# A layer of token mixing, state-space scan and top-two experts

A Trainium2 kernel in raw Bass, and a series of changes to it. Each change is traced through the code, then its result is given.

The kernel handles four units of 1024 rows (`UNITS` is 4, `UT` is 8 tiles of 128): attention-like mixing, PReLU, a centred norm, a state-space scan, a second norm, and two experts per row. The scalar, matmul and vector queues walk the same list of beats, and `due(name, m)` places step `name` of unit u at `unit_end(u)` plus a number from `BEAT`; the beats only fix each engine's own issue order, and semaphores order the engines against each other. Units 0 to 2 are routed: `count`, `place`, `give_slots`, `spread`, `owner_rows` and `owners` turn the choices into slot numbers and block owners, the GpSimd queue scatters rows to `slots_dram` and later gathers results, and unit 3 is computed densely. Expert work is cut into pieces that `expert_pieces_at` interleaves with the beats from beat 62 on. PSUM is shared tightly: the bank `turn` serves in turn the first norm, `count_bank`, `owner_bank` and `result_bank`.

## The inputs

The reference program's inputs, by name, type and shape:

~~~text
x: float32 [4, 1, 1024, 64]
L0_tok_d_gamma_batched: float32 [1024, 1024]
L0_tok_Wq: float32 [64, 64]
L0_tok_bq: float32 [64]
L0_tok_Wk: float32 [64, 64]
L0_tok_bk: float32 [64]
L0_tok_Wv: float32 [64, 64]
L0_tok_bv: float32 [64]
L0_tok_Wo: float32 [64, 64]
L0_tok_bo: float32 [64]
L0_tok_prelu_a: float32 []
L0_attn_Wx: float32 [64, 128]
L0_attn_bx: float32 [128]
L0_attn_Wbc: float32 [64, 256]
L0_attn_bbc: float32 [256]
L0_attn_Wd: float32 [64, 128]
L0_attn_bd: float32 [128]
L0_attn_Wy: float32 [128, 64]
L0_attn_by: float32 [64]
L0_ffn_gate_w: float32 [64, 16]
L0_ffn_gate_b: float32 [16]
L0_ffn_w1: float32 [16, 64, 128]
L0_ffn_w2: float32 [16, 64, 128]
L0_ffn_w3: float32 [16, 128, 64]
~~~

## The kernel

This version passes the check below. Parts that the changes do not touch are left out, as marked.

~~~python
from contextlib import ExitStack
import concourse.bass as bass
from concourse import mybir
F32 = mybir.dt.float32
BF16 = mybir.dt.bfloat16
I32 = mybir.dt.int32
ALU = mybir.AluOpType
ACT = mybir.ActivationFunctionType
AX_X = mybir.AxisListType.X
PE_ENGINE = mybir.EngineType.PE
SP_ENGINE = mybir.EngineType.SP
P = 128
NB, T, D = 4, 1024, 64
CH = 128
NE, HID = 16, 128
HALVES, UNITS = 2, 4
LAST = UNITS - 1
BH = NB // HALVES
CW = T // 2
JT = T // P
UT = BH * CW // P
TT = UT // BH
STEPS = JT
ALL_STEPS = UNITS * STEPS
DENSE_UNIT = 3
ROUTED_UNITS = (0, 1, 2)
PARTS = len(ROUTED_UNITS)
GB = 4
PAIRS = GB // 2
OWN = NE
OWN_GROUPS = OWN // GB
SHARED = 2 * UT
GROUPS = (OWN + SHARED) // GB
ROUTED = PARTS * GROUPS
def part_of(u):
    return ROUTED_UNITS.index(u)
def part_and_group(n):
    return divmod(n, GROUPS)
SHARED_NO = {n: i for i, n in enumerate(n for n in range(ROUTED) if part_and_group(n)[1] >= OWN_GROUPS)}
SHARED_AT = {i: n for n, i in SHARED_NO.items()}
DENSE = 2 * NE
ALL_GROUPS = ROUTED + DENSE
ALL_PAIRS = ALL_GROUPS // 2
EPS = 1e-5
LAST_TILES = 4
COMBINES = UT // LAST_TILES
D0, X0, B0, C0, SSMCOLS = 0, 128, 256, 384, 512
BK, BQ, BX, BB, BC, BD, PRELU, BO, BY, NVEC = 0, 1, 2, 3, 4, 5, 6, 7, 8, 9
NEG_A, NEG_BO, HALF_BD, NDER = 0, 1, 2, 3
VW, VB, VO, VCOLS = 0, 128, 256, 320
CG = P + 2 * NE
BEAT = {
    "relu": (1, 1), "sq1": (2, 2), "std1": (2, 4), "tanh_table": (6, 4), "turned": (4, 4), "tanh": (14, 6),
    "keep": (15, 11), "half": (21, 21), "sqrt_table": (14, 15), "sq2": (18, 18), "std2": (18, 18), "h": (20, 21),
    "center1": (2, 2), "turn": (5, 6), "d": (7, 7), "x": (8, 8), "b": (10, 12), "c": (12, 14), "out": (15, 16),
    "center2": (16, 17), "turn_h": (21, 19), "count": (24, 21), "owner_row": (28, 14), "prelu": (0, 0),
    "var1": (0, 3), "scale1": (5, 4), "xs": (9, 10), "bx": (11, 12), "scan0": (12, 14), "scan1": (12, 15),
    "read": (13, 15), "residual": (14, 15), "var2": (17, 18), "scale2": (18, 18), "rows2": (18, 1),
    "logits": (19, 18), "mark0": (19, 19), "one0": (22, 19), "mark1": (22, 20), "one1": (22, 21), "place": (26, 24),
    "slots": (26, 24), "spread": (26, 27), "owners": (31, 35), "weights": (24, 22), "dispatch": (4, 22),
}
ROUTING = ("count", "owner_row", "place", "slots", "spread", "owners")
DENSE_WORK = ("dispatch",)
MIX_LAG = 1
MIX_BUFS = 3
PV_LAG = 3
UB = 2 * STEPS
BEATS = UNITS * UB - 2 + PV_LAG + max(last for _, last in BEAT.values()) + 1
FIRST_PROJ_BEAT = 2
PROJ1_BEATS = {5: "V", 7: "K0", 8: "Q0", 9: "K1", 10: "Q1"}
GATE_W_BEAT = 12
SLOT_BUFS = 2
ACT_BUFS = 4
WEIGHTS_AFTER = (-2, -2, -2, -2, 1, 3, 3, 6, 7, 7, 8, 8)
GIVEN_PAIR = 6
FIRST_SPREAD = 8
X_PAIR = 4
FFN_BEAT = 62
FFN_RATES = (4, 4, 0, 1, 1, 0, 2, 1, 1, 0, 2, 0, 1, 0, 1, 0, 0, 0, 1, 2, 1, 2, 4, 0, 3, 0, 1)
POOL_ORDER = ("s0", "s1", "s2", "g0", "g1", "g2")
PIECES = 4
WEIGHT_BUFS = 8
RES_BUFS = 2
SPLIT = 3
LEAD = 2
DENSE_RUNS = (0, 0, 0, 32)
FIRST_TURN = 18
def items():
    order, e = [], 0
    for r, n in enumerate(DENSE_RUNS):
        order += [("dense", k) for k in range(e, e + n)]
        e += n
        if r < PARTS:
            order += [("routed", g) for g in range(r * GROUPS, (r + 1) * GROUPS)]
    return order
ITEMS = items()
ROUTED_POS = [ITEMS.index(("routed", g)) for g in range(ROUTED)]
DENSE_POS = [ITEMS.index(("dense", k)) for k in range(DENSE)]
COMBINE_AFTER = (11, 13, 15, 17, 21, 24)
WARM = 30
def unit_end(u):
    return UB * (u + 1) - 2 + PV_LAG
def due(name, m):
    units = ROUTED_UNITS if name in ROUTING else (DENSE_UNIT,) if name in DENSE_WORK else range(UNITS)
    return [u for u in units if m - unit_end(u) == BEAT[name][u == LAST]]
def scores_at(m):
    step = m // 2 if m % 4 == 2 else (m + 1) // 2
    return [step] if m % 4 in (2, 3) and 0 < step < ALL_STEPS else []
def pv_at(m):
    step = 2 * (m // 4 - 1) + m % 4
    return [step] if m % 4 < 2 and 0 <= step < ALL_STEPS else []
def piece_at(n):
    return n // PIECES - LEAD, n % PIECES
def expert_pieces_at(m):
    k = m - FFN_BEAT
    if not 0 <= k < len(FFN_RATES):
        return []
    first = sum(FFN_RATES[:k])
    return [piece_at(i) for i in range(first, first + FFN_RATES[k])]
def routed_pair(i):
    kind, g = ITEMS[2 * i] if 0 <= i < ALL_PAIRS else ("", 0)
    return g // 2 if kind == "routed" else None
END_AT = tuple(DENSE_POS[(c + 1) * NE - 1] // 2 + 1 for c in range(2))
TURN_AT = (max(END_AT[0] + 1, FIRST_TURN), END_AT[1])
ADD_AT = (TURN_AT[0] + 1, TURN_AT[1])
EARLY_PIECES = sum(len(expert_pieces_at(m)) for m in range(BEATS))
def out_order():
    order = []
    routed = [(u, m) for u in ROUTED_UNITS for m in range(COMBINES)]
    for n in range(ALL_PAIRS + 2):
        order += [part for part, at in zip(routed, COMBINE_AFTER) if at == n]
        if n in ADD_AT:
            order.append((DENSE_UNIT, ADD_AT.index(n)))
    return order
OUT_ORDER = out_order()
def build_layer(nc, xT, dgT, wqk, vecs, wssm, wgate, rows, wvo, wy, w12, w3, out):
    with ExitStack() as ctx:
        def sb(name, shape, dt=F32):
            return ctx.enter_context(nc.sbuf_tensor(name, shape, dt))
        def sem(name):
            return ctx.enter_context(nc.semaphore(name))
        slots_dram = [nc.dram_tensor(f"slots{r}", [GROUPS * GB * P, D], F32).ap() for r in range(PARTS)]
        results_dram = [nc.dram_tensor(f"results{r}", [GROUPS * GB * P, D], F32).ap() for r in range(PARTS)]
# ... lines 144 to 186 left out
        zeros = sb("zeros", [P, 256])
        logits = sb("logits", [P, UT, NE])
        best = sb("best", [P, 2, UT])
        top = sb("top", [P, 2, UT, NE])
# ... lines 191 to 204 left out
        weight = sb("weight", [P, UNITS, UT, 2])
        slots = sb("slots", [P, SLOT_BUFS, 2 * GB, D])
        slots_t = sb("slots_t", [P, 2, 2 * PAIRS, P])
        silu = sb("silu", [P, 2, 2, PAIRS * P])
# ... lines 209 to 211 left out
        nT2 = sb("nT2", [P, CW])
        dispatch = sb("dispatch", [P, 2, UT, NE])
        pick = xs[:, 0, :].bitcast(BF16).rearrange("p (e m) -> p e m", e=NE)
        spare_xs = xs[:, 1, :].bitcast(BF16)
# ... lines 216 to 220 left out
        ring = ctx.enter_context(nc.psum_tensor("ring", [P, 4, CW], F32))
        acc = ctx.enter_context(nc.psum_tensor("acc", [P, CW], F32))
        side = ctx.enter_context(nc.psum_tensor("side", [P, 2, CW], F32))
        turn = ctx.enter_context(nc.psum_tensor("turn", [P, CW], F32))
# ... lines 225 to 249 left out
        slot_done, owner_done = sem("slot_done"), sem("owner_done")
        spread_done, owner_row = sem("spread_done"), sem("owner_row")
        diff_done, half_done = sem("diff_done"), sem("half_done")
        raw_taken, scale_done = sem("raw_taken"), sem("scale_done")
        scattered = [sem(f"scattered{i}") for i in range(PARTS)]
        ld_slots = [sem(f"ld_slots{i}") for i in range(SLOT_BUFS)]
        sturned, sin_done = sem("sturned"), sem("sin_done")
        hid_done, silu_done, act_done = sem("hid_done"), sem("silu_done"), sem("act_done")
        res_done, res_read = sem("res_done"), sem("res_read")
        stored = [sem(f"stored{i}") for i in range(RES_BUFS)]
        gathered = [sem(f"gathered{i}") for i in range(PARTS * COMBINES)]
        x_turned, nT2_done = sem("x_turned"), sem("nT2_done")
        pieces_zeroed, pick_done = sem("pieces_zeroed"), sem("pick_done")
# ... lines 263 to 269 left out
        def unit_of(u):
            return u // 2, u % 2
        def load_of_dg(th, j):
            return ld_dg[4 * th + j // 2]
        def rows_b(b):
            return slice(b * D, (b + 1) * D)
        def slots_bank(i):
            return ring[:, i, :] if i < 2 else acc[:, :]
        result_bank = turn[:, :]
        sum_bank = side[:, 0, 0:CW // 2]
        x_bank = side[:, 0, :]
        given_bank = side[:, 1, :]
        def spread_bank(e):
            if e % 2 == 1:
                return side[:, 1, :]
            return side[:, 0, :] if e < NE // 2 else acc[:, :]
        def turned_sum(c):
            return side[:, 1, 0:GB * D]
        def cg_tiles():
            return side[:, :, 0:2 * CG].rearrange("p k (t c) -> p k t c", c=CG)
        def count_bank(u):
            return turn[:, 0:(UT + 1) * NE]
        def owner_bank(u):
            return turn[0:1, CW - SHARED:CW]
        def own_expert(block):
            return NE - 1 - block
        def hidden_banks(n):
            return ring[:, 2 * (n % 2):2 * (n % 2) + 2, :]
        def tiles(bank):
            return bank.rearrange("p (i d) -> p i d", d=D)
        KQ_ORDER = ("K0", "Q0", "K1", "Q1")
        def kq_bank(hh, name):
            if hh == 0:
                return side[:, 0 if name[0] == "K" else 1, :]
            return {"K0": turn[:, :], "Q0": side[:, 0, :], "K1": side[:, 1, :], "Q1": turn[:, :]}[name]
        def v_bank(hh, c):
            return (turn[:, :], acc[:, :])[c] if hh == 0 else side[:, c, :]
        def kq_part(hh, name):
            c = int(name[1])
            return kq[:, hh, 0 if name[0] == "K" else 1, c * CW:(c + 1) * CW]
        @block.sync
        def _(sp):
            def load_x(hh, c):
                sp.dma_start(xs[:, hh, c * CW:(c + 1) * CW],
                             xT[hh * BH:(hh + 1) * BH, :, c * CW:(c + 1) * CW].rearrange("b d t -> (b d) t")
                             ).then_inc(ld_x[hh][c], 16)
            def load_dg(th, jj):
                sp.dma_start(dg[:, th, 2 * jj:2 * jj + 2, :],
                             dgT[2 * jj * P:(2 * jj + 2) * P, th * CW:(th + 1) * CW]
                             .rearrange("(a p) t -> p a t", p=P)).then_inc(ld_dg[4 * th + jj], 16)
# ... lines 320 to 340 left out
            def load_slots(i):
                r, g = part_and_group(2 * i)
                if g == 0:
                    sp.wait_ge(scattered[r], 16 * 2 * UT)
                if i >= SLOT_BUFS:
                    sp.wait_ge(sturned, i - SLOT_BUFS + 1)
                sp.dma_start(slots[:, i % SLOT_BUFS, :, :],
                             slots_dram[r][g * GB * P:(g + 2) * GB * P, :]
                             .rearrange("(n p) c -> p n c", p=P)).then_inc(ld_slots[i % SLOT_BUFS], 16)
# ... lines 350 to 376 left out
            for u, m in OUT_ORDER:
                if u == DENSE_UNIT:
                    sp.wait_ge(summed, m + 1)
                else:
                    done += 1
                    sp.wait_ge(combined, done)
# ... lines 383 to 386 left out
        def _(pool):
            n = [0]
            def link(ins):
                n[0] += 1
                ins.then_inc(consts_pool, 1)
                pool.wait_ge(consts_pool, n[0])
# ... lines 393 to 401 left out
            link(pool.memset(center_m[D:P, D:P], -1.0 / D))
            link(pool.tensor_tensor(center_m[:, :], center_m[:, :], ident[:, :], ALU.add))
            link(pool.affine_select(out=before[:, :], in_=ones[:, :], compare_op=ALU.is_gt, fill=0.0,
                                    base=0, pattern=[[1, P]], channel_multiplier=-1))
            link(pool.memset(eps[:, :], EPS))
            link(pool.memset(ones16[:, :], 1.0))
            link(pool.memset(first_slot[:, :], 0.0))
            link(pool.memset(chosen[:, UT, :], 0.0))
            link(pool.iota(iota_i[:, :], [[-1, NE]], NE, 0))
            link(pool.tensor_copy(rank_of[:, :], iota_i[:, :]))
            link(pool.iota(iota_i[:, :], [[P, NE]], 0, P))
            pool.tensor_copy(block_at[:, :], iota_i[0:SHARED, :]).then_inc(consts, 1)
            pool.wait_ge(kq_proj, 4 * HALVES)
            pool.wait_ge(v_proj, 2 * HALVES)
            pool.memset(pieces[:, :, :, :], 0.0).then_inc(pieces_zeroed, 1)
            link(pool.tensor_copy(ident_b[:, :], ident[:, :]))
            link(pool.memset(pick[:, :, :], 1.0))
            for b in range(BH):
                half = pick[:, :, rows_b(b)]
                link(pool.affine_select(out=half, in_=half, compare_op=ALU.is_ge, fill=0.0,
                                        base=-D * b, pattern=[[-SPLIT, NE], [0, D]], channel_multiplier=1))
                link(pool.affine_select(out=half, in_=half, compare_op=ALU.is_ge, fill=0.0,
                                        base=D * b + SPLIT - 1, pattern=[[SPLIT, NE], [0, D]], channel_multiplier=-1))
            pool.nop().then_inc(pick_done, 1)
            def scatter(u):
                r = part_of(u)
                pool.wait_ge(zeroed, 16 * PARTS)
                pool.wait_ge(norm_done[1], u + 1)
                pool.wait_ge(slot_done, r + 1)
                for i in range(UT):
                    for k in range(2):
                        pool.indirect_dma_start(
                            out=slots_dram[r], out_offset=bass.IndirectOffsetOnAxis(ap=slot_i[:, r, k, i:i + 1], axis=0),
                            in_=n2[:, u % 2, i, :], in_offset=None).then_inc(scattered[r], 16)
            def gather(u):
                r = part_of(u)
                for i in range(RES_BUFS):
                    pool.wait_ge(stored[i], 16 * ((r + 1) * GROUPS // 2 // RES_BUFS))
                for i in range(UT):
                    for k in range(2):
                        pool.indirect_dma_start(
                            out=back_v[:, r, i, k, :], out_offset=None, in_=results_dram[r],
                            in_offset=bass.IndirectOffsetOnAxis(ap=slot_i[:, r, k, i:i + 1], axis=0)
                        ).then_inc(gathered[r * COMBINES + i // LAST_TILES], 16)
            for name in POOL_ORDER:
                u = int(name[1])
                if name[0] == "s":
                    scatter(u)
                else:
                    gather(u)
        @block.scalar
        def _(s):
            def take_kq(hh, name):
                n = 4 * hh + KQ_ORDER.index(name)
                s.wait_ge(kq_proj, n + 1)
                col = BK if name[0] == "K" else BQ
                s.activation(kq_part(hh, name), kq_bank(hh, name), ACT.Identity, bias=vec[:, col:col + 1]).then_inc(kq_done, 1)
            def relus(u):
                s.wait_ge(pv_done, (u + 1) * STEPS)
                if u >= 1:
                    s.wait_ge(c_done, u)
                if u >= 2:
                    s.wait_ge(h2_done, u - 1)
                s.activation(hT[:, u % 2, :], acc[:, :], ACT.Relu, bias=vec[:, BO:BO + 1]).then_inc(relu_done, 1)
                s.activation(relu_neg[:, :], acc[:, :], ACT.Relu, scale=-1.0, bias=der[:, NEG_BO:NEG_BO + 1]).then_inc(relu_done, 1)
            def norm_squares(which, u):
                s.wait_ge(cen_done[which], u + 1)
                if which == 0 and u >= 1:
                    s.wait_ge(var_done[1], u)
                if which == 1:
# ... lines 472 to 474 left out
                rows_ = (turn[:, :], n2[:, u % 2].rearrange("p i d -> p (i d)"))[which]
                if u == LAST:
                    s.activation(squares[:, :, :].rearrange("p i d -> p (i d)"), rows_, ACT.Square).then_inc(squared[which], 1)
                    return
                for i in range(UT):
                    last = s.activation(squares[:, i, :], rows_[:, i * D:(i + 1) * D], ACT.Square, accum_out=stats[:, which, 0, i:i + 1])
                last.then_inc(var_done[which], 1)
            def take_raw(u):
                s.wait_ge(cen_done[1], u + 1)
                if u >= 2:
                    s.wait_ge(scattered[part_of(u - 2)], 16 * 2 * UT)
                s.activation(n2[:, u % 2].rearrange("p (k t b) d -> p k t (b d)", k=2, b=BH), cg_tiles()[:, :, :, 0:P],
                             ACT.Copy).then_inc(raw_taken, 1)
            def norm_std(which, u):
                s.wait_ge(var_done[which], u + 1)
                s.activation(stats[:, which, 1, :], stats[:, which, 0, :], ACT.Sqrt, scale=1.0 / D,
                             bias=eps[:, 0:1]).then_inc(std_done[which], 1)
            def scale_rows(u):
                s.wait_ge(scale_done, u + 1)
                s.wait_ge(raw_taken, u + 1)
                for i in range(UT):
                    last = s.activation(n2[:, u % 2, i, :], n2[:, u % 2, i, :], ACT.Copy, scale=stats[:, 1, 2, i:i + 1])
                last.then_inc(norm_done[1], 1)
            def load_table(u, n, func):
                s.activation(spare[:, 4 * u + n:4 * u + n + 1], eps[:, :], func)
            def take_turned(u):
                s.wait_ge(turned, u + 1)
                s.activation(nT[:, :], turn[:, :], ACT.Copy).then_inc(nT_done, 1)
# ... lines 503 to 510 left out
            def take_keep(u):
                s.activation(keep[:, :, :], tnh[:, :, :], ACT.Copy, scale=-0.5, bias=0.5).then_inc(keep_done, 1)
            def take_h(u):
                s.wait_ge(h2_done, u + 1)
                s.activation(h[:, u].rearrange("p i d -> p (i d)"), side[:, 1, :], ACT.Copy).then_inc(h_done, 1)
            def take_x(u):
                s.wait_ge(x_turned, 1)
                s.activation(nT2[:, :], x_bank, ACT.Copy).then_inc(nT2_done, 1)
            def take_given():
                s.wait_ge(given_turned, 1)
                s.activation(given_t[:, :], given_bank, ACT.Copy).then_inc(given_done, 1)
            def take_sum(c):
                s.wait_ge(res_done, DENSE_POS[(c + 1) * NE - 1] + 1)
                s.activation(sum_t[:, c, :], sum_bank, ACT.Copy).then_inc(sum_done, 1)
            def half_tanhs(u):
                s.wait_ge(diff_done, u + 1)
                s.activation(half_tanh[:, u], diff[:, u], ACT.Tanh, scale=0.5).then_inc(half_done, 1)
            def take_slots(i):
                s.wait_ge(sturned, i + 1)
                if i >= 2:
                    s.wait_ge(hid_done, ROUTED_POS[2 * (i - 2) + 1] + 1)
                s.activation(slots_t[:, i % 2].rearrange("p n c -> p (n c)"), slots_bank(i), ACT.Copy).then_inc(sin_done, 1)
            def silus(n):
                s.wait_ge(hid_done, n + 1)
                if n >= 2:
                    s.wait_ge(act_done, n - 1)
                s.activation(silu[:, n % 2], hidden_banks(n)[:, :, 0:PAIRS * P], ACT.Silu).then_inc(silu_done, 1)
# ... lines 538 to 546 left out
            def expert_piece(i, piece):
                if piece == 0 and routed_pair(i + 1) is not None:
                    take_slots(routed_pair(i + 1))
                if piece in (1, 2) and 0 <= i < ALL_PAIRS:
                    silus(2 * i + piece - 1)
                if piece == 1 and i == X_PAIR:
                    take_x(DENSE_UNIT)
                if piece == 1 and i == GIVEN_PAIR:
                    take_given()
                if piece == 3:
                    if routed_pair(i - 1) is not None:
                        take_result(routed_pair(i - 1))
                    if i in END_AT:
                        take_sum(END_AT.index(i))
# ... lines 561 to 569 left out
            for m in range(BEATS):
# ... lines 571 to 587 left out
                for u in due("rows2", m):
                    if u < LAST:
                        scale_rows(u)
                for u in due("tanh_table", m):
# ... lines 592 to 607 left out
        def _(pe):
            def warm_up(n):
                for i in range(n):
                    pe.matmul(ring[:, 0, 0:P], ones[:, :], ones[:, :], start=True, stop=True)
            def project_kq(hh, name):
# ... lines 613 to 615 left out
                if hh == 0 and c == 1:
                    pe.wait_ge(kq_done, 1 if name == "K1" else 2)
                if hh == 1 and name == "K0":
                    pe.wait_ge(v_done, 1)
# ... lines 620 to 623 left out
                pe.wait_ge(ld_x[hh][c], 16)
                w0 = 0 if name[0] == "K" else P
                pe.matmul(kq_bank(hh, name), wqk_sb[:, w0:w0 + P], xs[:, hh, c * CW:(c + 1) * CW],
                          start=True, stop=True).then_inc(kq_proj, 1)
            def project_v(hh, c):
                pe.wait_ge(wv_done, 2 if c == 0 else 3)
                if hh == 1:
                    pe.wait_ge(kq_done, 4)
# ... lines 632 to 666 left out
            def center1(u):
                pe.wait_ge(prelu_done, u + 1)
                if u == 0:
                    pe.wait_ge(kq_done, 8)
                else:
                    pe.wait_ge(nT_done, u)
                if u >= 2:
# ... lines 674 to 685 left out
            def product(col, done):
                for b in range(BH):
                    mm = pe.matmul(side[:, b, :], wssm_sb[rows_b(b), col:col + CH], nT[rows_b(b), :], start=True, stop=True)
                mm.then_inc(done, 1)
            def product_d(u):
                pe.wait_ge(nT_done, u + 1)
                if u == 0:
                    pe.wait_ge(ld_small, 64)
                    pe.wait_ge(kq_done, 8)
                    pe.wait_ge(gate_w_done, 1)
                else:
                    pe.wait_ge(logits_done, u)
                    pe.wait_ge(h_done, u)
                product(D0, d_done)
            def product_x(u):
                pe.wait_ge(tanh_done, u + 1)
                product(X0, x_done)
            def product_b(u):
                pe.wait_ge(xs_done, u + 1)
                product(B0, b_done)
            def product_c(u):
                pe.wait_ge(bx_done, u + 1)
                product(C0, c_done)
            def ssm_out(u):
                pe.wait_ge(read_done, u + 1)
                for b in range(BH):
                    mm = pe.matmul(side[rows_b(b), 0, :], wy_sb[:, :], read[:, b, :], start=True, stop=True)
                mm.then_inc(wy_done, 1)
            def center2(u):
                pe.wait_ge(hT2_done, u + 1)
                for t in range(TT):
                    mm = pe.matmul(side[:, t // 2, t % 2 * CG:(t % 2 + 1) * CG], hT[:, u % 2, t * P:(t + 1) * P], cg[:, :],
                                   start=True, stop=True)
                mm.then_inc(cen_done[1], 1)
            def turn_h(u):
                pe.wait_ge(raw_taken, u + 1)
                pe.wait_ge(logits_done, u + 1)
                for t in range(TT):
                    mm = pe.transpose(side[:, 1, t * P:(t + 1) * P], hT[:, u % 2, t * P:(t + 1) * P], ident[:, :])
                mm.then_inc(h2_done, 1)
            def count(u):
                r = part_of(u)
                pe.wait_ge(chosen_done, r + 1)
# ... lines 729 to 741 left out
            def owner_rows(u):
# ... lines 743 to 748 left out
                pe.matmul(owner_bank(u), owner_col[0:SHARED, :], ident[0:SHARED, 0:SHARED],
                          start=True, stop=True).then_inc(owner_row, 1)
            owner = {}
            turn_free = [(nT_done, UNITS)]
# ... lines 753 to 862 left out
            def expert_piece(i, piece):
                if piece in (0, 1) and 0 <= i < ALL_PAIRS:
                    p = 2 * i + piece
                    if ITEMS[p][0] == "routed":
                        for q in range(PAIRS):
                            hidden(p, q)
                    else:
                        hidden_dense(p)
                if piece == 0 and i == X_PAIR:
                    turn_x(DENSE_UNIT)
                if piece == 0 and i == GIVEN_PAIR:
                    turn_given()
                if piece in (0, 1) and 0 <= 2 * (i - FIRST_SPREAD) < NE:
                    spread_gate(2 * (i - FIRST_SPREAD) + piece)
                if piece == 2 and 1 <= i <= ALL_PAIRS:
                    for p in (2 * i - 2, 2 * i - 1):
                        (result if ITEMS[p][0] == "routed" else result_dense)(p)
                if piece == 3:
                    if routed_pair(i + 2) is not None:
                        turn_slots(routed_pair(i + 2))
                    if i in TURN_AT:
                        turn_sum(TURN_AT.index(i))
# ... lines 885 to 893 left out
            for m in range(BEATS):
# ... lines 895 to 903 left out
                if m in PROJ1_BEATS:
                    if PROJ1_BEATS[m] == "V":
                        project_v(1, 0)
                        project_v(1, 1)
                    else:
                        project_kq(1, PROJ1_BEATS[m])
                if m == GATE_W_BEAT:
                    pe.wait_ge(ld_small, 64)
                    pe.wait_ge(kq_done, 6)
                    pe.matmul(side[:, 0, 0:2 * NE], center_m[:, :], wgate_sb[:, :], start=True, stop=True).then_inc(cg_done, 1)
                for u in due("count", m):
                    count(u)
                for u in due("owner_row", m):
                    owner_rows(u)
                for u in due("center2", m):
                    center2(u)
                for u in due("turn_h", m):
                    turn_h(u)
                for u in due("center1", m):
                    center1(u)
# ... lines 924 to 940 left out
        def _(dve):
            steps = [0]
            def link(ins):
                steps[0] += 1
                ins.then_inc(dve_step, 1)
                dve.wait_ge(dve_step, steps[0])
            def row_of(r, n):
                return r[:, :].unsqueeze(1).broadcast_to([P, n, r.shape[1]])
            def take_v(hh, c):
                dve.wait_ge(v_proj, 2 * hh + c + 1)
                dve.tensor_tensor(v[:, hh, c * JT // 2:(c + 1) * JT // 2].rearrange("p j b d -> p (j b) d"),
                                  tiles(v_bank(hh, c)), row_of(row_v, JT), ALU.add).then_inc(v_done, 1)
            def mix(step):
# ... lines 954 to 960 left out
                dve.tensor_tensor(mixed[:, step % MIX_BUFS], ring[:, r:r + 2, :],
                                  dg[:, u % 2, j, :].unsqueeze(1).broadcast_to([P, BH, CW]), ALU.mult).then_inc(mixed_done, 1)
            def prelu(u):
                dve.wait_ge(relu_done, 2 * u + 2)
                dve.scalar_tensor_tensor(out=hT[:, u % 2, :], in0=relu_neg[:, :], scalar=der[:, NEG_A:NEG_A + 1],
                                         in1=hT[:, u % 2, :], op0=ALU.mult, op1=ALU.add).then_inc(prelu_done, 1)
            def norm_var(which, u):
                dve.wait_ge(squared[which], 1)
                dve.tensor_reduce(stats[:, which, 0, :], squares[:, :, :], AX_X, ALU.add).then_inc(var_done[which], 1)
            def norm_scale(which, u):
                dve.wait_ge(std_done[which], u + 1)
                if which == 1:
                    if u >= 1:
                        dve.wait_ge(norm_done[1], u)
                    dve.reciprocal(stats[:, 1, 2, :], stats[:, 1, 1, :]).then_inc(scale_done, 1)
                    if u == LAST:
                        dve.wait_ge(scale_done, u + 1)
                        dve.wait_ge(raw_taken, u + 1)
# ... lines 979 to 996 left out
            def ssm_scan(u, b):
                dve.wait_ge(bx_done, u + 1)
                dve.wait_ge(keep_done, u + 1)
                if u >= 2:
                    dve.wait_ge(read_done, u - 1)
                start = 0.0 if u % 2 == 0 else state[:, b, 0, CW - 1:CW]
                dve.tensor_tensor_scan(state[:, b, u % 2, :], keep[:, b, :], drive[:, b, :], start,
                                       ALU.mult, ALU.add).then_inc(scan_done, 1)
            def ssm_read(u):
                dve.wait_ge(c_done, u + 1)
                dve.wait_ge(scan_done, 2 * u + 2)
                dve.scalar_tensor_tensor(out=read[:, :, :], in0=side[:, :, :], scalar=vec[:, BC:BC + 1],
                                         in1=state[:, :, u % 2, :], op0=ALU.add, op1=ALU.mult).then_inc(read_done, 1)
            def residual(u):
                dve.wait_ge(wy_done, u + 1)
                dve.scalar_tensor_tensor(out=hT[:, u % 2, :], in0=side[:, 0, :], scalar=vec[:, BY:BY + 1], in1=hT[:, u % 2, :],
                                         op0=ALU.add, op1=ALU.add).then_inc(hT2_done, 1)
            def take_logits(u):
                dve.wait_ge(cen_done[1], u + 1)
                dve.wait_ge(scale_done, u + 1)
                for k in range(2):
                    i = slice(k * UT // 2, (k + 1) * UT // 2)
                    raw = cg_tiles()[:, k, :, P:CG].rearrange("p t (b e) -> p t b e", b=BH)
                    scale = stats[:, 1, 2, i].rearrange("p (t b) -> p t b", b=BH).unsqueeze(3).broadcast_to([P, UT // 4, BH, NE])
                    link(dve.tensor_tensor(logits[:, i, :].rearrange("p (t b) e -> p t b e", b=BH), raw, scale, ALU.mult))
                dve.tensor_tensor(logits[:, :, :], logits[:, :, :], row_of(row, UT), ALU.add).then_inc(logits_done, 1)
            full = [P, UT, NE]
            def choose_marks(u, k):
                if k == 0:
                    dve.wait_ge(logits_done, u + 1)
                link(dve.tensor_reduce(best[:, k], logits[:, :, :], AX_X, ALU.max))
                link(dve.tensor_tensor(mark[:, :, :], logits[:, :, :], best[:, k].unsqueeze(2).broadcast_to(full), ALU.is_equal))
                link(dve.tensor_tensor(mark[:, :, :], mark[:, :, :], rank_of[:, :].unsqueeze(1).broadcast_to(full), ALU.mult))
            def choose_one(u, k):
                link(dve.tensor_reduce(r_b[:, k], mark[:, :, :], AX_X, ALU.max))
                link(dve.tensor_tensor(top[:, k], mark[:, :, :], r_b[:, k].unsqueeze(2).broadcast_to(full), ALU.is_equal))
                if k == 0:
                    link(dve.scalar_tensor_tensor(out=logits[:, :, :], in0=top[:, 0], scalar=-3e38, in1=logits[:, :, :],
                                                  op0=ALU.mult, op1=ALU.add))
                    return
# ... lines 1037 to 1040 left out
                dve.tensor_tensor(diff[:, u], best[:, 0], best[:, 1], ALU.subtract).then_inc(diff_done, 1)
            def place(u):
                n = UT * NE
                dve.wait_ge(count_done, part_of(u) + 1)
                ranks = count_bank(u)[:, 0:n].rearrange("p (i e) -> p i e", e=NE)
                link(dve.tensor_scalar(n_int[:, :], count_bank(u)[:, n:n + NE], 1.0, float(P - 1), ALU.max, ALU.add))
                link(dve.tensor_scalar(n_int[:, :], n_int[:, :], -P, None, ALU.bitwise_and))
                link(dve.tensor_tensor_scan(first_slot[:, 1:NE], ones16[:, 1:NE], n_int[:, 0:NE - 1], 0.0, ALU.mult, ALU.add))
                link(dve.scalar_tensor_tensor(out=slot[:, :, :], in0=ranks, scalar=float(P),
                                              in1=first_slot[:, :].unsqueeze(1).broadcast_to(full), op0=ALU.is_ge, op1=ALU.mult))
                dve.scalar_tensor_tensor(out=slot[:, :, :], in0=ranks, scalar=-float(P), in1=slot[:, :, :],
                                         op0=ALU.add, op1=ALU.add).then_inc(count_read, 1)
            def give_slots(u):
                r = part_of(u)
                dve.wait_ge(count_read, r + 1)
                link(dve.tensor_tensor(found[:, :, :, :], top[:, :, :, :],
                                       slot[:, :, :].unsqueeze(1).broadcast_to([P, 2, UT, NE]), ALU.mult))
                link(dve.tensor_reduce(slot_f[:, :, :], found[:, :, :, :], AX_X, ALU.add))
                dve.scalar_tensor_tensor(out=slot_i[:, r], in0=r_b[:, :, :], scalar=float(P), in1=slot_f[:, :, :],
                                         op0=ALU.mult, op1=ALU.add).then_inc(slot_done, 1)
            def spread(u):
                r = part_of(u)
                link(dve.tensor_tensor(is_past[:, :], first_slot[0:SHARED, :], block_at[:, :], ALU.is_le))
                if r >= 1:
                    dve.wait_ge(owner_row, r)
                dve.tensor_reduce(owner_col[:, :], is_past[:, :], AX_X, ALU.add).then_inc(spread_done, 1)
            def owners(u):
                r = part_of(u)
                dve.wait_ge(owner_row, r + 1)
                of_part = owner_i[:, r * SHARED:(r + 1) * SHARED]
                link(dve.tensor_scalar(of_part, owner_bank(u), -1.0, None, ALU.add))
                dve.tensor_scalar(of_part, of_part, NE - 1, None, ALU.bitwise_and).then_inc(owner_done, 1)
            def weights(u):
                dve.wait_ge(half_done, u + 1)
                for k in range(2):
                    link(dve.tensor_scalar(weight[:, u, :, k], half_tanh[:, u], 0.5 - k, 0.5, ALU.mult, ALU.add))
# ... lines 1077 to 1082 left out
            def dispatches(u):
                for k in range(2):
                    link(dve.tensor_tensor(dispatch[:, k], top[:, k], weight[:, u, :, k].unsqueeze(2).broadcast_to(full), ALU.mult))
                link(dve.tensor_tensor(dispatch[:, 0], dispatch[:, 0], dispatch[:, 1], ALU.add))
                dve.wait_ge(pieces_zeroed, 1)
                rest, left = (dispatch[:, k].rearrange("p (t b) e -> p t b e", b=BH) for k in range(2))
                high, mid, low = (pieces[:, :, :, n:SPLIT * NE:SPLIT] for n in range(SPLIT))
                link(dve.tensor_copy(high, rest))
# ... lines 1091 to 1103 left out
            def expert_piece(i, piece):
                if piece in (0, 1) and 0 <= 2 * (i - FIRST_SPREAD) < NE:
                    weigh(2 * (i - FIRST_SPREAD) + piece)
                if piece in (2, 3) and 0 <= i < ALL_PAIRS:
                    gated(2 * i + piece - 2)
                if piece == 1:
                    for c, at in enumerate(COMBINE_AFTER):
                        if at == i:
                            combine(*divmod(c, COMBINES))
                if piece == 3 and i in ADD_AT:
                    add_sum(ADD_AT.index(i))
            def combine(r, m):
                u = ROUTED_UNITS[r]
                i = slice(m * LAST_TILES, (m + 1) * LAST_TILES)
                dve.wait_ge(gathered[r * COMBINES + m], 16 * 2 * LAST_TILES)
                dve.wait_ge(h_done, u + 1)
                got = back_v[:, r, i]
                link(dve.tensor_tensor(got, got, weight[:, u, i, :].unsqueeze(3).broadcast_to([P, LAST_TILES, 2, D]), ALU.mult))
                link(dve.tensor_tensor(h[:, u, i], h[:, u, i], got[:, :, 0, :], ALU.add))
                dve.tensor_tensor(h[:, u, i], h[:, u, i], got[:, :, 1, :], ALU.add).then_inc(combined, 1)
            dve.wait_ge(ld_vec, 16)
            link(dve.tensor_scalar(der[:, NEG_A:NEG_BO + 1], vec[:, PRELU:BO + 1], -1.0, None, ALU.mult))
            dve.tensor_scalar(der[:, HALF_BD:HALF_BD + 1], vec[:, BD:BD + 1], 0.5, None, ALU.mult).then_inc(der_done, 1)
            dve.wait_ge(der_done, 1)
            dve.wait_ge(wvo_done, 1)
            dve.wait_ge(consts_pool, 3)
            dve.tensor_copy(wv[0:D, 0:D], acc[0:D, 0:D]).then_inc(wv_done, 1)
            dve.tensor_copy(wv[D:P, D:P], acc[D:P, 0:D]).then_inc(wv_done, 1)
            dve.tensor_copy(row_v[:, :], acc[:, D:2 * D]).then_inc(wv_done, 1)
            dve.wait_ge(wv_done, 3)
            take_v(0, 0)
            dve.wait_ge(consts, 1)
            for m in range(BEATS):
                if m >= MIX_LAG and (m - MIX_LAG) % 2 == 0 and m - MIX_LAG < 2 * ALL_STEPS:
                    mix((m - MIX_LAG) // 2)
                if m == FIRST_PROJ_BEAT:
                    take_v(0, 1)
                if m in PROJ1_BEATS and PROJ1_BEATS[m] == "V":
                    take_v(1, 0)
                    take_v(1, 1)
                if m == GATE_W_BEAT:
                    dve.wait_ge(cg_done, 1)
                    dve.tensor_copy(gate_w[:, :], side[:, 0, 0:2 * NE]).then_inc(gate_w_done, 1)
                for u in due("place", m):
                    place(u)
                for u in due("slots", m):
                    give_slots(u)
                for u in due("spread", m):
                    spread(u)
                for u in due("owners", m):
                    owners(u)
                for u in due("weights", m):
                    weights(u)
                for u in due("dispatch", m):
                    dispatches(u)
                if LAST in due("var2", m):
                    norm_var(1, LAST)
                for u in due("scale2", m):
                    norm_scale(1, u)
                for u in due("logits", m):
                    take_logits(u)
                for k in range(2):
                    for u in due(f"mark{k}", m):
                        choose_marks(u, k)
                    for u in due(f"one{k}", m):
                        choose_one(u, k)
                for u in due("prelu", m):
                    prelu(u)
                if LAST in due("var1", m):
                    norm_var(0, LAST)
                for u in due("scale1", m):
                    norm_scale(0, u)
                for u in due("xs", m):
                    ssm_xs(u)
                for u in due("bx", m):
                    ssm_bx(u)
                for b in range(BH):
                    for u in due(f"scan{b}", m):
                        ssm_scan(u, b)
                for u in due("read", m):
                    ssm_read(u)
                for u in due("residual", m):
                    residual(u)
                for n, piece in expert_pieces_at(m):
                    expert_piece(n, piece)
            for piece_no in range(EARLY_PIECES, (LEAD + ALL_PAIRS + 2) * PIECES):
                expert_piece(*piece_at(piece_no))
def kernel(**inputs):
    import numpy as np
    import concourse.bacc as bacc
    from concourse.bass_utils import run_bass_kernel_spmd as run
    def a(name):
        return np.asarray(inputs[name])
    def both(m):
        return np.concatenate([m, m], axis=0)
    def diagonal(m):
        z = np.zeros_like(m)
        return np.concatenate([np.concatenate([m, z], axis=1), np.concatenate([z, m], axis=1)], axis=0)
    wbc, bbc = a("L0_attn_Wbc"), a("L0_attn_bbc")
    n = wbc.shape[1] // 2
    wqk = np.concatenate([diagonal(a("L0_tok_Wk")), diagonal(a("L0_tok_Wq"))], axis=1)
    wssm = both(np.concatenate([a("L0_attn_Wd"), a("L0_attn_Wx"), wbc[:, :n], wbc[:, n:]], axis=1))
    vecs = np.stack([both(a("L0_tok_bk")), both(a("L0_tok_bq")), a("L0_attn_bx"), bbc[:n], bbc[n:], a("L0_attn_bd"),
                     np.broadcast_to(a("L0_tok_prelu_a"), (P,)), both(a("L0_tok_bo")), both(a("L0_attn_by"))], axis=1)
    wv_t = a("L0_tok_Wv").T
    wvo = np.concatenate([wv_t, wv_t, np.broadcast_to(a("L0_tok_bv")[:, None], (D, P)), a("L0_tok_Wo")], axis=1)
    w12 = np.concatenate([a("L0_ffn_w1"), a("L0_ffn_w2")], axis=2).reshape(NE * D, 2 * HID)
    arrays = {
        "xT": a("x").reshape(NB, T, D).transpose(0, 2, 1),
        "dgT": a("L0_tok_d_gamma_batched").T,
        "wqk": wqk, "vecs": vecs, "wssm": wssm, "wgate": diagonal(a("L0_ffn_gate_w")),
        "rows": np.broadcast_to(a("L0_ffn_gate_b"), (P, NE)),
        "wvo": wvo, "wy": a("L0_attn_Wy"), "w12": w12,
        "w3": a("L0_ffn_w3").transpose(1, 0, 2).reshape(HID, -1),
# ... lines 1218 to 1220 left out
    args = [nc.dram_tensor(k, m.shape, mybir.dt.from_np(m.dtype), kind="ExternalInput").ap() for k, m in arrays.items()]
    out = nc.dram_tensor("out", (NB, T, D), F32, kind="ExternalOutput").ap()
# ... lines 1223 to 1226 left out
~~~

## The check

Each version is built for the chip and then run in the instruction-level simulator with its race detector on. The run must end, and the outputs must be finite and agree with the reference within bounds. A version can fail by a data race (a PSUM bank conflict among them), a semaphore race, a deadlock, NaN or inf, wrong values, a read of memory that it has not written, or a refusal by the build. The simulator fills memory that was never written with NaN and refuses most reads of bytes that still belong to an earlier tile.

## Change 1, to the kernel above

~~~diff
--- before.py
+++ after.py
@@ -53,11 +53,11 @@
     "relu": (1, 1), "sq1": (2, 2), "std1": (2, 4), "tanh_table": (6, 4), "turned": (4, 4), "tanh": (14, 6),
     "keep": (15, 11), "half": (21, 21), "sqrt_table": (14, 15), "sq2": (18, 18), "std2": (18, 18), "h": (20, 21),
     "center1": (2, 2), "turn": (5, 6), "d": (7, 7), "x": (8, 8), "b": (10, 12), "c": (12, 14), "out": (15, 16),
-    "center2": (16, 17), "turn_h": (21, 19), "count": (24, 21), "owner_row": (28, 14), "prelu": (0, 0),
+    "center2": (16, 17), "turn_h": (21, 19), "count": (24, 24), "owner_row": (30, 28), "prelu": (0, 0),
     "var1": (0, 3), "scale1": (5, 4), "xs": (9, 10), "bx": (11, 12), "scan0": (12, 14), "scan1": (12, 15),
     "read": (13, 15), "residual": (14, 15), "var2": (17, 18), "scale2": (18, 18), "rows2": (18, 1),
-    "logits": (19, 18), "mark0": (19, 19), "one0": (22, 19), "mark1": (22, 20), "one1": (22, 21), "place": (26, 24),
-    "slots": (26, 24), "spread": (26, 27), "owners": (31, 35), "weights": (24, 22), "dispatch": (4, 22),
+    "logits": (19, 18), "mark0": (19, 19), "one0": (22, 19), "mark1": (22, 20), "one1": (22, 21), "place": (27, 26),
+    "slots": (28, 26), "spread": (28, 26), "owners": (33, 31), "weights": (24, 22), "dispatch": (4, 22),
 }
 ROUTING = ("count", "owner_row", "place", "slots", "spread", "owners")
 DENSE_WORK = ("dispatch",)
@@ -102,7 +102,8 @@
     return UB * (u + 1) - 2 + PV_LAG
 def due(name, m):
     units = ROUTED_UNITS if name in ROUTING else (DENSE_UNIT,) if name in DENSE_WORK else range(UNITS)
-    return [u for u in units if m - unit_end(u) == BEAT[name][u == LAST]]
+    last = ROUTED_UNITS[-1] if name in ROUTING else LAST
+    return [u for u in units if m - unit_end(u) == BEAT[name][u == last]]
 def scores_at(m):
     step = m // 2 if m % 4 == 2 else (m + 1) // 2
     return [step] if m % 4 in (2, 3) and 0 < step < ALL_STEPS else []
@@ -438,6 +439,8 @@
                 for i in range(RES_BUFS):
                     pool.wait_ge(stored[i], 16 * ((r + 1) * GROUPS // 2 // RES_BUFS))
                 for i in range(UT):
+                    if i == UT // 2:
+                        pool.wait_ge(gathered[r * COMBINES], 16 * UT)
                     for k in range(2):
                         pool.indirect_dma_start(
                             out=back_v[:, r, i, k, :], out_offset=None, in_=results_dram[r],
@@ -1144,12 +1147,6 @@
                 if m == GATE_W_BEAT:
                     dve.wait_ge(cg_done, 1)
                     dve.tensor_copy(gate_w[:, :], side[:, 0, 0:2 * NE]).then_inc(gate_w_done, 1)
-                for u in due("place", m):
-                    place(u)
-                for u in due("slots", m):
-                    give_slots(u)
-                for u in due("spread", m):
-                    spread(u)
                 for u in due("owners", m):
                     owners(u)
                 for u in due("weights", m):
@@ -1184,6 +1181,12 @@
                     ssm_read(u)
                 for u in due("residual", m):
                     residual(u)
+                for u in due("place", m):
+                    place(u)
+                for u in due("slots", m):
+                    give_slots(u)
+                for u in due("spread", m):
+                    spread(u)
                 for n, piece in expert_pieces_at(m):
                     expert_piece(n, piece)
             for piece_no in range(EARLY_PIECES, (LEAD + ALL_PAIRS + 2) * PIECES):
~~~

The change retimes the routing steps by last routed unit, runs `place`, `give_slots` and `spread` later in the beat while `owners` stays early, and adds a mid-loop wait in `gather`. Two things are to be checked: whether the DMAs issued before that wait bring `gathered[r * COMBINES]` to `16 * UT`, and whether `owners` for each unit comes after the `spread` that its `owner_row` depends on.

Before `i == UT // 2` the loop in `gather` has issued i = 0 to 3 with two k each, eight DMAs. All add to `gathered[r * COMBINES + i // LAST_TILES]`, where i // 4 is 0, and 8 x 16 = 128 = `16 * UT`. The indices 0, 2 and 4 belong to one part each. The `stored` waits stand before the loop, so the eight DMAs land without any later instruction, and the wait is met.

`spread` falls in beats 45, 61 and 75, `owner_row` in 47, 63 and 77, `owners` in 50, 66 and 80, so each `owners` follows its own `spread` and the `owner_row` between them. `place` (44, 60, 75) follows `count` (41, 57, 73). In beat 80 `owners(2)` is issued ahead of `residual(3)`, which needs `ssm_out(3)` of beat 81. The results of beat 80 write `turn`, where `owner_bank` lies, and need `owners(2)`; that needs only matmul work up to beat 77. The matmul queue passes to beat 81 and `residual(3)` gets its `wy_done`.

Verdict: it passes the check.

Result: the version passed the check.

## Change 2, on top of change 1

~~~diff
--- before.py
+++ after.py
@@ -430,6 +430,8 @@
                 pool.wait_ge(norm_done[1], u + 1)
                 pool.wait_ge(slot_done, r + 1)
                 for i in range(UT):
+                    if i == UT // 2:
+                        pool.wait_ge(scattered[r], 16 * UT)
                     for k in range(2):
                         pool.indirect_dma_start(
                             out=slots_dram[r], out_offset=bass.IndirectOffsetOnAxis(ap=slot_i[:, r, k, i:i + 1], axis=0),
@@ -439,8 +441,6 @@
                 for i in range(RES_BUFS):
                     pool.wait_ge(stored[i], 16 * ((r + 1) * GROUPS // 2 // RES_BUFS))
                 for i in range(UT):
-                    if i == UT // 2:
-                        pool.wait_ge(gathered[r * COMBINES], 16 * UT)
                     for k in range(2):
                         pool.indirect_dma_start(
                             out=back_v[:, r, i, k, :], out_offset=None, in_=results_dram[r],
~~~

The change removes the halfway wait on `gathered[r * COMBINES]` from `gather` and adds a halfway wait on `scattered[r]` to `scatter`. Two things are to be checked: whether the first half of the scatter DMAs alone brings `scattered[r]` to `16 * UT`, and whether `combine` reads `back_v` only after its own `gathered` semaphore shows that all of its gathers have landed.

`scatter` issues two DMAs for each i, and i = 0 to 3 come before the wait. That is eight DMAs of 16, 128 in all, and `16 * UT` is 128 as well. `scattered[r]` takes increments from part r alone. `zeroed`, `norm_done[1]` and `slot_done` are awaited ahead of the loop, and the Trainium skill's page on DMA says that DMA engines do not wait on semaphores themselves, so the eight land without any instruction behind the wait. The first half alone meets it, and `load_slots` still asks for the full `16 * 2 * UT`, 256.

`combine(r, m)` reads `back_v[:, r, i]` for tiles 4m to 4m + 3. Those tiles are filled by eight gathers, four values of i with two k, all on `gathered[r * COMBINES + m]`, since `i // LAST_TILES` is m there and nowhere else. Its wait is `16 * 2 * LAST_TILES` = 128, exactly their sum. The removed wait only spaced the two halves of the issue, and the second half writes other tiles on another semaphore. Every read of `back_v` stays behind its own data.

Verdict: it passes the check.

Result: the version passed the check.

## Change 3, on top of change 2

~~~diff
--- before.py
+++ after.py
@@ -430,8 +430,6 @@
                 pool.wait_ge(norm_done[1], u + 1)
                 pool.wait_ge(slot_done, r + 1)
                 for i in range(UT):
-                    if i == UT // 2:
-                        pool.wait_ge(scattered[r], 16 * UT)
                     for k in range(2):
                         pool.indirect_dma_start(
                             out=slots_dram[r], out_offset=bass.IndirectOffsetOnAxis(ap=slot_i[:, r, k, i:i + 1], axis=0),
~~~

The change removes the halfway wait on `scattered[r]` from `scatter`, so all of a unit's indirect DMAs are issued without a pause. Two things are to be checked: whether `load_slots` and `take_raw` still wait for the full `16 * 2 * UT` on `scattered`, and whether the scatter DMAs in flight together write distinct rows of `slots_dram[r]`.

`scatter` issues 8 x 2 = 16 DMAs per part, and 16 x 16 = 256 is `16 * 2 * UT`. `load_slots` waits for that count at group 0 of part r, before its first read of `slots_dram[r]`. `take_raw` waits for it on `scattered[part_of(u - 2)]` before it overwrites `n2[:, u % 2]`, for units 2 and 3 on parts 0 and 1. Both ask for every DMA of the part, so neither leaned on the halfway count of 128.

`give_slots` forms `P * r_b + slot_f`. A rank below 128 gives row `(r_b - 1) * P + rank`, inside that expert's own block; a higher rank adds `first_slot`, the padded sum over earlier experts, and lands from row 16 x 128 upward in blocks of its own. The two choices of a row differ, because `choose_one` puts -3e38 on the first. Different experts or ranks thus name different rows. A repeated row would also have lost data with the halfway wait, which changed only the order of two halves; eight DMAs were in flight together in the version it starts from. The order of landing does not matter.

Verdict: it passes the check.

Result: the version passed the check.
